# Graph attention layer followed by a three-step gated graph network

A Trainium2 kernel in raw Bass, and a series of changes to it. Each change is traced through the code, then its result is given.

The kernel runs a graph attention layer over 8 batches and then a gated graph network of three steps over the same batches, taken in pairs. Each part gives every engine its own instruction stream: the sync engine issues the DMAs, the tensor engine multiplies and transposes into PSUM, the scalar and vector engines evacuate PSUM and do the pointwise work, and GpSimd computes the power for the normalisations. Operands are split into a high and a low part, and three products stand for each full-precision one. Counting semaphores order everything across engines, with waits written as linear functions of the batch, turn and tile indices. In the gated part `result` holds the residual and output rows of batches 0 to 6, while `last_result`, a view of `hT[0]`, holds those of batch 7.

## The inputs

The reference program's inputs, by name, type and shape:

~~~text
x: float32 [8, 1024, 256]
adj: float32 [1024, 1024]
L0_gnn_W: float32 [256, 256]
L0_gnn_a: float32 [512, 1]
L0_gnn_beta: float32 [1]
L1_gnn_w3_w: float32 [256, 512]
L1_gnn_w3_b: float32 [256]
L1_gnn_u3_w: float32 [256, 256]
L1_gnn_u3_b: float32 [256]
L1_gnn_w4_w: float32 [256, 512]
L1_gnn_w4_b: float32 [256]
L1_gnn_w5_w: float32 [256, 512]
L1_gnn_w5_b: float32 [256]
L1_gnn_u5_w: float32 [256, 256]
L1_gnn_u5_b: float32 [256]
~~~

## The kernel

This version passes the check below. Parts that the changes do not touch are left out, as marked.

~~~python
from contextlib import ExitStack
import concourse.bass as bass
from concourse import mybir
F32 = mybir.dt.float32
F32R = mybir.dt.float32r
ALU = mybir.AluOpType
ACT = mybir.ActivationFunctionType
P = 128
BATCHES, NODES, FEAT = 8, 1024, 256
NT = NODES // P
KC = FEAT // P
HALF = 512
PER_BANK = HALF // P
HALVES = NODES // HALF
W3, U3, W43, W5, U5 = range(5)
SLOPE, EPS = 0.2, 1e-5
LOWEST = -3.0e38
STEPS = 3
GROUP = NT // 2
EXT = FEAT + 2
STORED = 3 * 16
FACTOR = {W3: 1.0, U3: 1.0, W43: 1.0, W5: 1.0, U5: 0.5}
class Shared:
    pass
def f32(ap):
    return ap.bitcast(F32)
def split_products(pairs):
    return [prod for w_hi, w_lo, m_hi, m_lo in pairs for prod in ((w_hi, m_hi), (w_hi, m_lo), (w_lo, m_hi))]
def attention_part(nc, shared, sem, own, x, adj, W, a, beta, gate_weights, biases, x1_out, x1_hi_out, x1_lo_out):
# ... lines 30 to 103 left out
    LAST = BATCHES - 1
    TURNED = [(t, half) for t in range(NT) for half in range(HALVES)]
    for at, gate in ((3, W3), (6, W43), (9, W5), (12, U3), (15, U5)):
        TURNED.insert(at, gate)
    QUOTAS = [2, 2, 3, 3, 3, 3, 3, 2]
    REST_USE = len(TURNED) - QUOTAS[-1]
# ... lines 110 to 114 left out
    XT, ROW = 4, 2
    USES = XT + ROW + NT
    LOS = XT + NT
    def ahead(b, u, it, lead, following, stage):
        if it + lead < NT:
            stage(b, u, it + lead)
        elif following:
            stage(b + 1, 1 - u, it + lead - NT)
# ... lines 123 to 126 left out
    def sync(sp):
# ... lines 128 to 134 left out
        def load_residual(b, wait=True):
            if wait:
                sp.wait_ge(sum_ready, 2 * b)
            sp.dma_start(x_res[:, :, :], x_tiles[b]).then_inc(res_loaded, 16)
        def store(b, g):
            tiles = slice(g * GROUP, (g + 1) * GROUP)
            sp.wait_ge(x1_lo_ready, 2 * b + g + 1)
            for dst, src in ((x1_out, x1[:, :, :]), (x1_hi_out, f32(x1_hi[:, :, :])), (x1_lo_out, f32(x1_lo[:, :, :]))):
                sp.dma_start(dst[b, :, tiles, :], src).then_inc(stored, 16)
# ... lines 144 to 146 left out
        load_x(1)
        load_residual(0, wait=False)
        for n, bias_vector in enumerate(biases):
            sp.dma_start(bias_in[:, n, :], bias_vector.rearrange("(k p) -> p k", p=P), allow_slow_non_contiguous=True).then_inc(bias_loaded, 16)
# ... lines 151 to 155 left out
        w3, w4, w5, u3, u5 = (w.rearrange("(k p) i -> p k i", p=P) for w in gate_weights)
        sp.wait_ge(prep_ready, USES * LAST + XT)
        for dst, src in ((w3_in, w3), (w4_in, w4)):
            sp.dma_start(dst, src).then_inc(wide_loaded, 16)
# ... lines 160 to 163 left out
        load_residual(LAST)
        sp.wait_ge(stored, STORED * 2 + 1)
        sp.wait_ge(turned, TURNED.index(W43) + 1)
        sp.dma_start(f32(shared.state_hi[:, :, :]), x1_hi_out[0]).then_inc(state_loaded, 16)
# ... lines 168 to 172 left out
    def tensor(pe):
        def prep(b, u, r):
            out = prep_bank[r % 2]
            if r >= 2 or not (isinstance(b, int) and b == 0):
                pe.wait_ge(prep_hi, USES * b + r - 1)
                lo = lo_count(r - 2) if r >= 2 else r - 1
                pe.wait_ge(prep_lo, LOS * b + lo)
                if r < 2:
                    pe.wait_ge(beta_h_ready, NT * b + r - 1)
                elif r - 2 >= XT + ROW:
                    pe.wait_ge(beta_h_ready, NT * b + r - 2 - XT - ROW + 1)
            if r < XT:
                if r == 0:
                    pe.wait_ge(x_loaded, 16 * b + 16)
                k, half = divmod(r, HALVES)
                for t in range(PER_BANK):
                    last = nc.tensor.transpose(out[:, t * P:(t + 1) * P],
                                               x_in[:, half * PER_BANK + t, k * P:(k + 1) * P], ident[:, :])
                last.then_inc(prep_ready, 1)
                return
            if r == XT:
                pe.wait_ge(prep_hi, USES * b + XT)
                pe.wait_ge(prep_lo, LOS * b + XT)
            if r < XT + ROW:
                cols = slice((r - XT) * HALF, (r - XT + 1) * HALF)
                prods = split_products([(wa2_hi[:, k, :], wa2_lo[:, k, :], xT_hi[:, k, cols], xT_lo[:, k, cols])
                                        for k in range(KC)])
                dst = out[:, :]
            else:
                cols = slice((r - XT - ROW) * P, (r - XT - ROW + 1) * P)
                prods = split_products([(xT_hi[:, k, cols], xT_lo[:, k, cols], W_hi[:, k, :], W_lo[:, k, :])
                                        for k in range(KC)])
                dst = out[:, 0:EXT]
            for n, (w, m) in enumerate(prods):
                last = nc.tensor.matmul(dst, w, m, start=(n == 0), stop=(n == len(prods) - 1))
            last.then_inc(prep_ready, 1)
# ... lines 209 to 234 left out
        def turn_operand(v, what):
            out = prep_bank[v % 2]
            if v < 2:
                pe.wait_ge(prep_hi, USES * BATCHES)
                pe.wait_ge(prep_lo, LOS * BATCHES)
                pe.wait_ge(beta_h_ready, NT * BATCHES)
# ... lines 241 to 258 left out
            last.then_inc(turned, 1)
        def steps(b, u, its, following):
            for it in its:
                ahead(b, u, it, 1, following, subtract_high)
                if not following and it == NT - 1:
                    pe.wait_ge(rest_ready, 1)
                    pe.wait_ge(turned_hi, REST_USE - 1)
                    nc.tensor.transpose(prep_bank[REST_USE % 2][0:1, 0:P], rest_bits[:, NT:NT + 1], ident[:, :]).then_inc(rest_turned, 1)
                mix(b, u, it)
                ahead(b, u, it, 2, following, turn_probs)
                if following and it < USES // 2:
                    prep(b + 1, 1 - u, 2 * it)
                    prep(b + 1, 1 - u, 2 * it + 1)
                if not following:
                    for v, what in turned_in(it):
                        turn_operand(v, what)
# ... lines 275 to 291 left out
    def scalar(act):
        def prep(b, u, r):
            act.wait_ge(prep_ready, USES * b + r + 1)
            src = prep_bank[r % 2]
            if r < XT:
                k, half = divmod(r, HALVES)
                nc.scalar.activation(xT_hi[:, k, half * HALF:(half + 1) * HALF], src[:, :], ACT.Copy).then_inc(prep_hi, 1)
            elif r < XT + ROW:
                half = r - XT
                nc.scalar.activation(s2_row[u][:, half * HALF:(half + 1) * HALF], src[:, :], ACT.Copy).then_inc(prep_hi, 1)
            else:
                t = r - XT - ROW
                nc.scalar.activation(h_hi[u][:, t, :], src[:, 0:FEAT], ACT.Copy).then_inc(prep_hi, 1)
                nc.scalar.activation(beta_h[u][:, t, :], src[:, 0:FEAT], ACT.Copy, scale=beta_col[:, 0:1]).then_inc(beta_h_ready, 1)
        def score(b, u, it):
            act.wait_ge(prep_hi, USES * b + XT + ROW)
            act.wait_ge(prep_lo, LOS * b + XT + it + 1)
            if started(b, it):
# ... lines 310 to 333 left out
        def operand_hi(v, what):
# ... lines 335 to 339 left out
            else:
                t, half = what
                nc.scalar.activation(adjT_hi[:, half * PER_BANK:(half + 1) * PER_BANK, t * P:(t + 1) * P],
                                     bank.rearrange("p (k n) -> p k n", k=PER_BANK), ACT.Copy).then_inc(turned_hi, 1)
        def steps(b, u, its, following, first=False):
            for it in its:
                ahead(b, u, it, 1, following, low_probs)
                ahead(b, u, it, 4, following, score)
                ahead(b, u, it, 3, following, exponentials)
                if it == 1 and not first:
                    elu_exp(b - 1, 1)
                if it == 5:
                    elu_exp(b, 0)
                ahead(b, u, it, 2, following, high_probs)
                if following and it < USES // 2:
                    prep(b + 1, 1 - u, 2 * it)
                    prep(b + 1, 1 - u, 2 * it + 1)
                if not following:
                    for v, what in turned_in(it):
                        operand_hi(v, what)
# ... lines 360 to 387 left out
    def vector(dve):
        def prep(b, u, r):
            if XT <= r < XT + ROW:
                return
            src = prep_bank[r % 2]
            dve.wait_ge(prep_hi, USES * b + r + 1)
            if r < XT:
                k, half = divmod(r, HALVES)
                cols = slice(half * HALF, (half + 1) * HALF)
                nc.vector.tensor_tensor(xT_lo[:, k, cols], src[:, :], f32(xT_hi[:, k, cols]), ALU.subtract).then_inc(prep_lo, 1)
            else:
                t = r - XT - ROW
                dve.wait_ge(beta_h_ready, NT * b + t + 1)
                nc.vector.tensor_copy(s1[u][:, t:t + 1], src[:, FEAT:FEAT + 1])
                nc.vector.tensor_tensor(h_lo[u][:, t, :], src[:, 0:FEAT], f32(h_hi[u][:, t, :]), ALU.subtract).then_inc(prep_lo, 1)
        def leaky_relu(b, u, it):
            dve.wait_ge(logits_ready, NT * b + it + 1)
            s = logits[it % 2][:, :]
            nc.vector.scalar_tensor_tensor(out=s, in0=s, scalar=SLOPE, in1=s, op0=ALU.mult, op1=ALU.max).then_inc(leaky, 1)
        def mask(b, u, it):
# ... lines 408 to 412 left out
            nc.vector.tensor_scalar(neg_max[:, u, it:it + 1], row_max[:, u, it:it + 1], -1.0, None,
                                    ALU.mult).then_inc(neg_max_ready, 1)
        def invert_sums(b, u, it):
            dve.wait_ge(probs_ready, NT * b + it + 1)
            nc.vector.reciprocal(inv_sum[:, u, it:it + 1], row_sum[:, u, it:it + 1]).then_inc(inv_ready, 1)
        def normalise_mix(b, u, it):
            dve.wait_ge(inv_ready, NT * b + it + 1)
            dve.wait_ge(mix_ready, NT * b + it + 1)
            nc.vector.scalar_tensor_tensor(out=mixed[:, it, :], in0=mix_bank[it % 2][:, 0:FEAT],
                                           scalar=inv_sum[:, u, it:it + 1], in1=beta_h[u][:, it, :],
                                           op0=ALU.mult, op1=ALU.add).then_inc(mixed_ready, 1)
        def negative_part(b, g):
            dve.wait_ge(mixed_ready, NT * b + GROUP * (g + 1))
            nc.vector.tensor_scalar(elu_neg[:, :], mixed[:, g * GROUP:(g + 1) * GROUP, :].rearrange("p t f -> p (t f)"),
                                    0.0, None, ALU.min).then_inc(neg_ready, 1)
        def add_parts(b, g):
            m = mixed[:, g * GROUP:(g + 1) * GROUP, :].rearrange("p t f -> p (t f)")
            dve.wait_ge(neg_exp_ready, 2 * b + g + 1)
            nc.vector.scalar_tensor_tensor(out=m, in0=m, scalar=0.0, in1=elu_neg[:, :],
                                           op0=ALU.max, op1=ALU.add).then_inc(elu_ready, 1)
        def add_residual(b, g):
            m = mixed[:, g * GROUP:(g + 1) * GROUP, :].rearrange("p t f -> p (t f)")
            dve.wait_ge(elu_ready, 2 * b + g + 1)
            dve.wait_ge(res_loaded, 16 * b + 16)
            nc.vector.scalar_tensor_tensor(out=m, in0=m, scalar=-1.0,
                                           in1=x_res[:, g * GROUP:(g + 1) * GROUP, :].rearrange("p t f -> p (t f)"),
                                           op0=ALU.add, op1=ALU.add).then_inc(sum_ready, 1)
        def take_stats(b, g):
# ... lines 441 to 443 left out
            last.then_inc(stats_ready, 1)
        def take_moments(b, g):
            dve.wait_ge(adj_loaded[0], 16)
            dve.wait_ge(stats_ready, 2 * b + g + 1)
            for t in range(GROUP):
                last = nc.vector.bn_aggr(moments[:, g, t, :], stats[:, g, t, :])
            last.then_inc(moments_ready, 1)
        def take_variance(b, g):
            dve.wait_ge(adj_loaded[0], 16)
            dve.wait_ge(moments_ready, 2 * b + g + 1)
            nc.vector.tensor_scalar(var_eps[:, g, :], moments[:, g, :, 1], EPS, None, ALU.add).then_inc(var_ready, 1)
        def normalise(b, g):
            dve.wait_ge(stored, STORED * (2 * b + g) + 1)
            dve.wait_ge(rstd_ready, 2 * b + g + 1)
            for t in range(GROUP):
                last = nc.vector.tensor_scalar(x1[:, t, :], mixed[:, g * GROUP + t, :],
                                               moments[:, g, t, 0:1], rstd[:, g, t:t + 1], ALU.subtract, ALU.mult)
            last.then_inc(x1_ready, 1)
        def high_part(b, g):
            dve.wait_ge(x1_ready, 2 * b + g + 1)
            nc.vector.tensor_copy(x1_hi[:, :, :], x1[:, :, :]).then_inc(x1_hi_ready, 1)
        def gate_sums(what):
            if what == W3:
                dve.wait_ge(wide_loaded, 32)
                for w in (w3_in, w4_in):
                    nc.vector.tensor_tensor(w[:, :, 0:FEAT], w[:, :, 0:FEAT], w[:, :, FEAT:2 * FEAT], ALU.add).then_inc(halves_added, 1)
                dve.wait_ge(halves_added, 2)
                nc.vector.tensor_tensor(gate_in[W43], gate_in[W43], gate_in[W3], ALU.subtract).then_inc(w43_ready, 1)
            if what == W5:
                dve.wait_ge(late_loaded, 48)
# ... lines 474 to 479 left out
        def bias_sums():
# ... lines 481 to 484 left out
            dve.wait_ge(bias_sum, 3)
            nc.vector.tensor_scalar(bias[:, 0:2, :], bias[:, 0:2, :], 0.5, None, ALU.mult).then_inc(bias_sum, 1)
        def beyond_high(t):
            nc.vector.tensor_reduce(rest_bits[:, t:t + 1], adj_rows[:, t, :].bitcast(mybir.dt.uint16)[:, 0::2],
# ... lines 489 to 504 left out
        BEFORE_EARLY = {1: (normalise, 0), 2: (high_part, 0), 3: (take_stats, 1), 4: (take_variance, 1)}
        BEFORE_LATE = {0: (negative_part, 1), 1: (add_parts, 1), 2: (add_residual, 1), 3: (take_moments, 1), 4: (normalise, 1),
                       5: (high_part, 1)}
        OWN_EARLY = {6: add_residual, 7: take_moments}
        OWN_LATE = {4: negative_part, 5: add_parts, 6: take_stats, 7: take_variance}
        def steps(b, u, its, following, first=False):
            for it in its:
                if not following and it:
                    for v, what in turned_in(it - 1):
                        if isinstance(what, int):
                            gate_lo(v, what)
                if following and 1 <= it <= USES // 2:
                    prep(b + 1, 1 - u, 2 * it - 2)
                    prep(b + 1, 1 - u, 2 * it - 1)
                if not first and it in BEFORE_EARLY:
                    stage, g = BEFORE_EARLY[it]
                    stage(b - 1, g)
                if it in OWN_EARLY:
                    OWN_EARLY[it](b, 0)
                if it:
                    invert_sums(b, u, it - 1)
                elif not first:
                    invert_sums(b - 1, 1 - u, NT - 1)
                ahead(b, u, it, 4, following, leaky_relu)
                if it:
                    normalise_mix(b, u, it - 1)
                elif not first:
                    normalise_mix(b - 1, 1 - u, NT - 1)
                ahead(b, u, it, 4, following, mask)
                if not first and it in BEFORE_LATE:
                    stage, g = BEFORE_LATE[it]
                    stage(b - 1, g)
                if it in OWN_LATE:
                    OWN_LATE[it](b, 0)
                if not following:
                    operands(it)
        dve.sem_inc(stored, 1)
        dve.wait_ge(weights_loaded, 48)
        n = 0
        for k in range(KC):
            for c in range(2):
                if n:
                    dve.wait_ge(wa_ready, n)
                nc.vector.tensor_tensor_reduce(wa_scrap, W_ext[:, k, 0:FEAT], a_row[:, c * FEAT:(c + 1) * FEAT], 1.0, 0.0,
                                               ALU.mult, ALU.add, W_ext[:, k, FEAT + c:FEAT + c + 1]).then_inc(wa_ready, 1)
                n += 1
        dve.wait_ge(wa_ready, n)
        nc.vector.tensor_copy(W_hi[:, :, :], W_ext[:, :, :]).then_inc(W_hi_ready, 1)
        dve.wait_ge(W_hi_ready, 1)
        nc.vector.tensor_tensor(W_lo[:, :, :], W_ext[:, :, :], f32(W_hi[:, :, :]), ALU.subtract).then_inc(W_hi_ready, 1)
        dve.wait_ge(W_hi_ready, 2)
        for k in range(KC):
            nc.vector.tensor_copy(wa2_hi[:, k, :], f32(W_hi[:, k, FEAT + 1:EXT]).to_broadcast([P, P]))
            last = nc.vector.tensor_copy(wa2_lo[:, k, :], f32(W_lo[:, k, FEAT + 1:EXT]).to_broadcast([P, P]))
        last.then_inc(W_ready, 1)
        dve.wait_ge(ident_ready, 1)
        nc.vector.tensor_copy(ident_r[:, :], ident[:, :])
        nc.vector.tensor_scalar(minus_ident[:, :], ident[:, :], -1.0, None, ALU.mult).then_inc(minus_ready, 1)
        done = 0
        for it, until in enumerate((8, 9, 11, 14)):
            for r in range(done, until):
                prep(0, 0, r)
            done = until
            leaky_relu(0, 0, it)
            mask(0, 0, it)
        steps(0, 0, range(6), True, first=True)
        with dve.Fori(0, BATCHES // 2 - 1) as pair:
            for u in range(2):
                steps(2 * pair + u, u, range(6, NT), True)
                steps(2 * pair + u + 1, 1 - u, range(6), True)
        steps(BATCHES - 2, 0, range(6, NT), True)
        gate_sums(W3)
        steps(BATCHES - 1, 1, range(NT), False)
        normalise(BATCHES - 1, 0)
        invert_sums(BATCHES - 1, 1, NT - 1)
        normalise_mix(BATCHES - 1, 1, NT - 1)
        negative_part(BATCHES - 1, 1)
        high_part(BATCHES - 1, 0)
        for stage in (add_parts, add_residual, take_stats, take_moments, take_variance, normalise, high_part):
            stage(BATCHES - 1, 1)
    def gpsimd(pool):
        nc.gpsimd.memset(ident[:, :], 0.0).then_inc(ident_zero, 1)
        nc.gpsimd.memset(minus_half[:, :], -0.5).then_inc(ident_zero, 1)
        pool.wait_ge(ident_zero, 2)
        nc.gpsimd.affine_select(out=ident[:, :], in_=ident[:, :], compare_op=ALU.not_equal, fill=1.0, base=0,
                                pattern=[[-1, P]], channel_multiplier=1).then_inc(ident_ready, 1)
        def group(b, g):
            pool.wait_ge(var_ready, 2 * b + g + 1)
            nc.gpsimd.tensor_tensor(rstd[:, g, :], var_eps[:, g, :], minus_half[:, :], ALU.pow).then_inc(rstd_ready, 1)
            pool.wait_ge(x1_hi_ready, 2 * b + g + 1)
            nc.gpsimd.tensor_tensor(x1_lo[:, :, :], x1[:, :, :], f32(x1_hi[:, :, :]), ALU.subtract).then_inc(x1_lo_ready, 1)
        with pool.Fori(0, BATCHES) as b:
            for g in range(2):
                group(b, g)
    return sync, tensor, scalar, vector, gpsimd
def gated_part(nc, shared, sem, own, x1_in, x1_hi_in, x1_lo_in, out):
# ... lines 601 to 608 left out
    aT_hi = own("aT_hi", [P, KC, NODES], F32R)
    aT_lo = own("aT_lo", [P, KC, NODES], F32R)
    hT_hi = [own(f"hT_hi{s}", [P, KC, NODES], F32R) for s in range(2)]
    hT_lo = [own(f"hT_lo{s}", [P, KC, NODES], F32R) for s in range(2)]
    stats = own("out_stats", [P, NT, 6])
    moments = own("out_moments", [P, NT, 2])
    var_eps = own("out_var_eps", [P, NT])
    rstd = own("out_rstd", [P, NT])
    minus_half = own("out_minus_half", [P, NT])
    hT = [adj_rows[:, 2 * s:2 * s + 2, :] for s in range(2)]
    z_tanh = adj_rows[:, 4:6, :]
    result = adj_rows[:, 6:8, :].rearrange("p a (t f) -> p (a t) f", f=FEAT)
    last_result = hT[0].rearrange("p a (t f) -> p (a t) f", f=FEAT)
    x1_stored, state_loaded, residual_loaded, stored = shared.x1_stored, shared.state_loaded, sem("residual_loaded"), sem("out_stored")
    adj_done, aT_hi_ready, aT_lo_ready = sem("adj_done"), sem("aT_hi_ready"), sem("aT_lo_ready")
    first_turned, hT_copied = sem("first_turned"), sem("hT_copied")
    hT_hi_ready = [sem(f"hT_hi_ready{s}") for s in range(2)]
    hT_lo_ready = [sem(f"hT_lo_ready{s}") for s in range(2)]
    z_done, z_ready, r_done, r_ready = sem("z_done"), sem("z_ready"), sem("r_done"), sem("r_ready")
    reset_ready, reset_hi_ready, reset_lo_ready = sem("reset_ready"), sem("reset_hi_ready"), sem("reset_lo_ready")
    cand_done, cand_ready = sem("cand_done"), sem("cand_ready")
    diff_ready, scaled_ready, hT_ready = sem("diff_ready"), sem("scaled_ready"), sem("hT_ready")
    turned_back, h_hi_ready, h_lo_ready = sem("turned_back"), sem("h_hi_ready"), sem("h_lo_ready")
    y_ready, y_stats, y_moments, y_var, y_rstd, y_normal = (
        sem("y_ready"), sem("y_stats"), sem("y_moments"), sem("y_var"), sem("y_rstd"), sem("y_normal"))
    last_loaded, power_ready, adj_turned, adjT_lo_ready = sem("last_loaded"), sem("power_ready"), sem("adj_turned"), sem("adjT_lo_ready")
    PAIRS, TURNS = BATCHES // 2, 2 * STEPS
    out_tiles = out.rearrange("b (t p) f -> b p t f", p=P)
    PIECES = [(c, o) for c in range(HALVES) for o in range(KC)]
    ADJ_TILES = [(t, half_) for t in range(NT) for half_ in range(HALVES)]
    def half(c):
        return slice(c * HALF, (c + 1) * HALF)
    def chunk(k):
        return slice(k * P, (k + 1) * P)
    def sync(sp):
        def load_state(pair, s, wait=True):
            if wait:
                sp.wait_ge(adj_done, 4 * (TURNS * pair + s))
            b = 2 * pair + s
            sp.dma_start(f32(h_hi[:, :, :]), x1_hi_in[b]).then_inc(state_loaded, 16)
            sp.dma_start(f32(h_lo[:, :, :]), x1_lo_in[b]).then_inc(state_loaded, 16)
        def load_residual(b, wait=True):
            if wait:
                sp.wait_ge(stored, 16 * b)
            sp.dma_start(result[:, :, :], x1_in[b]).then_inc(residual_loaded, 16)
        def store(b):
            sp.wait_ge(y_normal, b + 1)
            sp.dma_start(out_tiles[b], result[:, :, :]).then_inc(stored, 16)
        sp.wait_ge(x1_stored, STORED * 2 * BATCHES + 1)
        sp.wait_ge(adj_done, 1)
        load_residual(0, wait=False)
        load_state(0, 1)
        with sp.Fori(0, PAIRS - 1) as pair:
            load_state(pair + 1, 0)
            store(2 * pair)
            load_residual(2 * pair + 1)
            load_state(pair + 1, 1)
            store(2 * pair + 1)
            load_residual(2 * pair + 2)
        sp.wait_ge(turned_back, 4 * (TURNS * PAIRS - 1))
        sp.dma_start(last_result, x1_in[BATCHES - 1]).then_inc(last_loaded, 16)
        store(BATCHES - 2)
        for q in range(4):
            tiles = slice(2 * q, 2 * q + 2)
            sp.wait_ge(y_normal, BATCHES + q)
            sp.dma_start(out_tiles[BATCHES - 1][:, tiles, :], last_result[:, tiles, :]).then_inc(stored, 16)
        sp.wait_ge(stored, 16 * (BATCHES + 3))
    def gpsimd(pool):
        nc.gpsimd.memset(minus_half[:, :], -0.5).then_inc(power_ready, 1)
        pool.wait_ge(power_ready, 1)
        with pool.Fori(0, BATCHES - 1) as b:
            pool.wait_ge(y_var, b + 1)
            nc.gpsimd.tensor_tensor(rstd[:, :], var_eps[:, :], minus_half[:, :], ALU.pow).then_inc(y_rstd, 1)
        for q in range(4):
            tiles = slice(2 * q, 2 * q + 2)
            pool.wait_ge(y_var, BATCHES + q)
            nc.gpsimd.tensor_tensor(rstd[:, tiles], var_eps[:, tiles], minus_half[:, tiles], ALU.pow).then_inc(y_rstd, 1)
    def tensor(pe):
        def network(with_rest):
# ... lines 688 to 710 left out
            def turn_back(n, s, q):
                for t in range(2):
                    for k in range(KC):
                        col = (2 * q + t) * P
                        last = nc.tensor.transpose(lower[q][:, t * FEAT + k * P:t * FEAT + (k + 1) * P],
                                                   hT[s][:, k, col:col + P], ident[:, :])
                last.then_inc(turned_back, 1)
            def gate(bank_, prods, start, stop):
                for i, (w, m) in enumerate(prods):
# ... lines 720 to 725 left out
            def update(n, pair, step, s, c):
                for o in range(KC):
# ... lines 728 to 732 left out
                    pe.wait_ge(aT_lo_ready, 4 * n + 2 * c + 2)
                    gate(upper[q][:, :], weights(W3, o, aT_hi, aT_lo, half(c)), False, True).then_inc(z_done, 1)
            def reset_gate(n, c):
                for o in range(KC):
                    q = 2 * c + o
                    pe.wait_ge(z_ready, 4 * n + q + 1)
                    gate(upper[q][:, :], weights(W43, o, aT_hi, aT_lo, half(c)), False, True).then_inc(r_done, 1)
            def candidate_neighbours(n, back, c):
                for o in range(KC):
                    q = 2 * c + o
                    if back is not None:
                        pe.wait_ge(back[0], back[1] + q + 1)
                    gate(lower[q][:, :], weights(W5, o, aT_hi, aT_lo, half(c)), True, False)
            def candidate_reset(n, c):
                pe.wait_ge(reset_lo_ready, 4 * n + 2 * c + 2)
                for o in range(KC):
                    gate(lower[2 * c + o][:, :], weights(U5, o, reset_hi, reset_lo, slice(0, HALF)), False, True).then_inc(cand_done, 1)
            def turn(pair, j, first=False):
                n = TURNS * pair + j
                step, s = divmod(j, 2)
                if step == 0:
                    pe.wait_ge(state_loaded, 32 * (2 * pair + s + 1))
                else:
                    pe.wait_ge(h_lo_ready, 16 * pair + 4 * (j - 1))
                neighbours(n, pair, step, 0)
                if step == 0:
                    if first:
                        pe.wait_ge(shared.mixed_ready, NT * BATCHES)
                        pe.wait_ge(shared.turned_hi, shared.uses)
                    turn_first(n, pair, s)
                neighbours(n, pair, step, 1)
                back = None
                if not first:
                    pe.wait_ge(hT_ready, 4 * n)
                    back = (y_ready, 8 * pair - 4 if j == 0 else 8 * pair) if j in (0, TURNS - 1) else (h_lo_ready, 16 * pair + 4 * (j - 1))
                def back_half(c):
                    if not first:
                        pe.wait_ge(aT_lo_ready, 4 * n + 2 * c + 2)
                        for q in (2 * c, 2 * c + 1):
                            turn_back(n, 1 - s, q)
                back_half(0)
                update(n, pair, step, s, 0)
                back_half(1)
                update(n, pair, step, s, 1)
                reset_gate(n, 0)
                candidate_neighbours(n, back, 0)
                reset_gate(n, 1)
                candidate_reset(n, 0)
                candidate_neighbours(n, back, 1)
                candidate_reset(n, 1)
# ... lines 783 to 789 left out
            for q in range(4):
                pe.wait_ge(cand_ready, 4 * (TURNS * PAIRS - 1) + q + 1)
                pe.wait_ge(hT_ready, 4 * (TURNS * PAIRS - 1) + 2 * (q // 2) + 2)
                turn_back(TURNS * PAIRS, 1, q)
        def turn_adjacency():
            for v, (t, half_) in enumerate(ADJ_TILES):
                if v >= 4:
                    pe.wait_ge(adjT_lo_ready, v - 3)
                for j in range(PER_BANK):
                    col = half_ * HALF + j * P
                    last = nc.tensor.transpose(lower[v % 4][:, j * P:(j + 1) * P], adj_rows[:, t, col:col + P], ident[:, :])
                last.then_inc(adj_turned, 1)
            pe.wait_ge(adjT_lo_ready, len(ADJ_TILES))
        pe.wait_ge(shared.turned_hi, shared.uses)
        pe.wait_ge(shared.gate_lo_ready, len(gates_lo))
# ... lines 805 to 811 left out
    def scalar(act):
# ... lines 813 to 817 left out
        def first_state(pair, s):
            for q, (c, k) in enumerate(PIECES):
                act.wait_ge(first_turned, 8 * pair + 4 * s + q + 1)
                nc.scalar.activation(hT[s][:, k, half(c)], upper[q][:, :], ACT.Copy).then_inc(hT_copied, 1)
                nc.scalar.activation(hT_hi[s][:, k, half(c)], upper[q][:, :], ACT.Copy).then_inc(hT_hi_ready[s], 1)
        def state_hi(pair, j):
            n = TURNS * pair + j
            for q in range(4):
                act.wait_ge(turned_back, 4 * n - 4 + q + 1)
                nc.scalar.activation(h_hi[:, 2 * q:2 * q + 2, :], lower[q][:, :].rearrange("p (t f) -> p t f", t=2),
                                     ACT.Copy).then_inc(h_hi_ready, 1)
        def update(n, c):
            for o in range(KC):
                q = 2 * c + o
                act.wait_ge(z_done, 4 * n + q + 1)
                nc.scalar.activation(z_tanh[:, o, half(c)], upper[q][:, :], ACT.Tanh, bias=bias[:, 0, o:o + 1],
                                     scale=0.5).then_inc(z_ready, 1)
        def reset_gate(n, c):
            for o in range(KC):
                q = 2 * c + o
                act.wait_ge(r_done, 4 * n + q + 1)
                if c:
                    act.wait_ge(reset_lo_ready, 4 * n + o + 1)
                nc.scalar.activation(reset[:, o, :], upper[q][:, :], ACT.Tanh, bias=bias[:, 1, o:o + 1],
                                     scale=0.5).then_inc(r_ready, 1)
# ... lines 843 to 856 left out
        def new_state_hi(n, s, c):
            for o in range(KC):
                act.wait_ge(hT_ready, 4 * n + 2 * c + o + 1)
                nc.scalar.activation(hT_hi[s][:, o, half(c)], hT[s][:, o, half(c)], ACT.Copy).then_inc(hT_hi_ready[s], 1)
        def turn(pair, j, first=False):
            n = TURNS * pair + j
            step, s = divmod(j, 2)
            neighbours_hi(n, 0)
            if step == 0:
                first_state(pair, s)
            neighbours_hi(n, 1)
            if j not in (0, TURNS - 1):
                state_hi(pair, j)
            update(n, 0)
            update(n, 1)
            reset_gate(n, 0)
            reset_parts(n, 0)
            reset_gate(n, 1)
            candidate(n, 0)
            reset_parts(n, 1)
            if step < STEPS - 1:
                new_state_hi(n, s, 0)
            candidate(n, 1)
            if step < STEPS - 1:
                new_state_hi(n, s, 1)
# ... lines 882 to 888 left out
    def vector(dve):
# ... lines 890 to 895 left out
        def first_state_lo(pair, s):
            for q, (c, k) in enumerate(PIECES):
                dve.wait_ge(hT_hi_ready[s], 4 * STEPS * pair + q + 1)
                nc.vector.tensor_tensor(hT_lo[s][:, k, half(c)], upper[q][:, :], f32(hT_hi[s][:, k, half(c)]),
                                        ALU.subtract).then_inc(hT_lo_ready[s], 1)
        def state_lo(pair, j):
            for q in range(4):
                dve.wait_ge(h_hi_ready, 16 * pair + 4 * (j - 1) + q + 1)
                nc.vector.tensor_tensor(h_lo[:, 2 * q:2 * q + 2, :], lower[q][:, :].rearrange("p (t f) -> p t f", t=2),
                                        f32(h_hi[:, 2 * q:2 * q + 2, :]), ALU.subtract).then_inc(h_lo_ready, 1)
        def reset_gate(n, s, c):
            for o in range(KC):
                q = 2 * c + o
                dve.wait_ge(r_ready, 4 * n + q + 1)
                nc.vector.scalar_tensor_tensor(out=reset[:, o, :], in0=reset[:, o, :], scalar=1.0, in1=hT[s][:, o, half(c)],
                                               op0=ALU.add, op1=ALU.mult).then_inc(reset_ready, 1)
            for o in range(KC):
                q = 2 * c + o
                dve.wait_ge(reset_hi_ready, 4 * n + q + 1)
                nc.vector.tensor_tensor(reset_lo[:, o, :], reset[:, o, :], f32(reset_hi[:, o, :]),
                                        ALU.subtract).then_inc(reset_lo_ready, 1)
        def new_state(n, s, c):
            for o in range(KC):
                q = 2 * c + o
                piece = hT[s][:, o, half(c)]
                dve.wait_ge(cand_ready, 4 * n + q + 1)
                nc.vector.tensor_tensor(cand[:, o, :], cand[:, o, :], piece, ALU.subtract).then_inc(diff_ready, 1)
                dve.wait_ge(diff_ready, 4 * n + q + 1)
                nc.vector.scalar_tensor_tensor(out=cand[:, o, :], in0=z_tanh[:, o, half(c)], scalar=1.0, in1=cand[:, o, :],
                                               op0=ALU.add, op1=ALU.mult).then_inc(scaled_ready, 1)
                dve.wait_ge(scaled_ready, 4 * n + q + 1)
                nc.vector.scalar_tensor_tensor(out=piece, in0=cand[:, o, :], scalar=0.5, in1=piece,
                                               op0=ALU.mult, op1=ALU.add).then_inc(hT_ready, 1)
        def new_state_lo(pair, step, s, c):
            for o in range(KC):
                dve.wait_ge(hT_hi_ready[s], 4 * (STEPS * pair + step + 1) + 2 * c + o + 1)
                nc.vector.tensor_tensor(hT_lo[s][:, o, half(c)], hT[s][:, o, half(c)], f32(hT_hi[s][:, o, half(c)]),
                                        ALU.subtract).then_inc(hT_lo_ready[s], 1)
        def add_residual(back, result):
            for q in range(4):
                tiles = slice(2 * q, 2 * q + 2)
                dve.wait_ge(turned_back, back + q + 1)
                nc.vector.tensor_tensor(result[:, tiles, :], lower[q][:, :].rearrange("p (t f) -> p t f", t=2),
                                        result[:, tiles, :], ALU.add).then_inc(y_ready, 1)
        def result_norm(b):
            for q in range(4):
                dve.wait_ge(y_ready, 4 * b + q + 1)
                for t in range(2):
                    last = nc.vector.bn_stats(stats[:, 2 * q + t, :], result[:, 2 * q + t, :])
                last.then_inc(y_stats, 1)
            dve.wait_ge(power_ready, 1)
            dve.wait_ge(y_stats, 4 * b + 4)
            for t in range(NT):
                last = nc.vector.bn_aggr(moments[:, t, :], stats[:, t, :])
            last.then_inc(y_moments, 1)
            dve.wait_ge(y_moments, b + 1)
            nc.vector.tensor_scalar(var_eps[:, :], moments[:, :, 1], EPS, None, ALU.add).then_inc(y_var, 1)
        def result_scale(b):
            dve.wait_ge(y_rstd, b + 1)
            for t in range(NT):
                last = nc.vector.tensor_scalar(result[:, t, :], result[:, t, :], moments[:, t, 0:1], rstd[:, t:t + 1],
                                               ALU.subtract, ALU.mult)
            last.then_inc(y_normal, 1)
        def turn(pair, j, first=False):
            n = TURNS * pair + j
            step, s = divmod(j, 2)
            b = None if first else 2 * pair - 1 if j == 0 else 2 * pair if j == TURNS - 1 else None
            neighbours_lo(n, 0)
            if step == 0:
                first_state_lo(pair, s)
            neighbours_lo(n, 1)
            if b is not None:
                dve.wait_ge(residual_loaded, 16 * b + 16)
                add_residual(4 * n - 4, result)
            elif not first:
                state_lo(pair, j)
            if b is not None:
                result_norm(b)
            reset_gate(n, s, 0)
            if b is not None:
                result_scale(b)
            reset_gate(n, s, 1)
            new_state(n, s, 0)
            if step < STEPS - 1:
                new_state_lo(pair, step, s, 0)
            new_state(n, s, 1)
            if step < STEPS - 1:
                new_state_lo(pair, step, s, 1)
        dve.wait_ge(shared.rest_known, 1)
        rest = dve.value_load(adj_rest[0:1, 0:1].bitcast(mybir.dt.int32))
        with dve.If(rest != 0):
            dve.wait_ge(x1_stored, STORED * 2 * BATCHES + 1)
            for v, (t, half_) in enumerate(ADJ_TILES):
                blocks, cols = slice(half_ * PER_BANK, (half_ + 1) * PER_BANK), slice(t * P, (t + 1) * P)
                dve.wait_ge(adj_turned, v + 1)
                nc.vector.tensor_tensor(adjT_lo[:, blocks, cols], lower[v % 4][:, :].rearrange("p (k n) -> p k n", k=PER_BANK),
                                        f32(adjT_hi[:, blocks, cols]), ALU.subtract).then_inc(adjT_lo_ready, 1)
        turn(0, 0, first=True)
        with dve.Fori(0, PAIRS - 1) as pair:
            for j in range(1, TURNS):
                turn(pair, j)
            turn(pair + 1, 0)
        for j in range(1, TURNS):
            turn(PAIRS - 1, j)
        dve.wait_ge(last_loaded, 16)
        add_residual(4 * (TURNS * PAIRS) - 4, last_result)
        for q in range(4):
            dve.wait_ge(y_ready, 4 * (BATCHES - 1) + q + 1)
            for t in (2 * q, 2 * q + 1):
                last = nc.vector.bn_stats(stats[:, t, :], last_result[:, t, :])
            last.then_inc(y_stats, 1)
            dve.wait_ge(y_stats, 4 * (BATCHES - 1) + q + 1)
            for t in (2 * q, 2 * q + 1):
                last = nc.vector.bn_aggr(moments[:, t, :], stats[:, t, :])
            last.then_inc(y_moments, 1)
            dve.wait_ge(y_moments, BATCHES + q)
            nc.vector.tensor_scalar(var_eps[:, 2 * q:2 * q + 2], moments[:, 2 * q:2 * q + 2, 1], EPS, None, ALU.add).then_inc(y_var, 1)
        for q in range(4):
            dve.wait_ge(y_rstd, BATCHES + q)
            for t in (2 * q, 2 * q + 1):
                last = nc.vector.tensor_scalar(last_result[:, t, :], last_result[:, t, :], moments[:, t, 0:1], rstd[:, t:t + 1],
                                               ALU.subtract, ALU.mult)
            last.then_inc(y_normal, 1)
    return sync, tensor, scalar, vector, gpsimd
def graph_network(nc, x, adj, W, a, beta, w3_w, w3_b, u3_w, u3_b, w4_w, w4_b, w5_w, w5_b, u5_w, u5_b, out):
    shape = [BATCHES, P, NT, FEAT]
    x1 = [nc.dram_tensor(name, shape, F32, kind="Internal").ap() for name in ("x1_rows", "x1_hi_rows", "x1_lo_rows")]
    with ExitStack() as ctx:
        def sb(name, shape, dt=F32):
            return ctx.enter_context(nc.sbuf_tensor(name, shape, dt))
        def sem(name):
            return ctx.enter_context(nc.semaphore(name))
        shared = Shared()
# ... lines 1029 to 1034 left out
        shared.lower = [ctx.enter_context(nc.psum_tensor(f"lower{k}", [P, HALF], F32)) for k in range(4)]
        shared.upper = [ctx.enter_context(nc.psum_tensor(f"upper{k}", [P, HALF], F32)) for k in range(4)]
# ... lines 1037 to 1040 left out
        with ExitStack() as first:
            def own(name, shape, dt=F32):
                return first.enter_context(nc.sbuf_tensor(name, shape, dt))
# ... lines 1044 to 1068 left out
_INS = ['x', 'adj', 'L0_gnn_W', 'L0_gnn_a', 'L0_gnn_beta', 'L1_gnn_w3_w', 'L1_gnn_w3_b', 'L1_gnn_u3_w', 'L1_gnn_u3_b',
        'L1_gnn_w4_w', 'L1_gnn_w4_b', 'L1_gnn_w5_w', 'L1_gnn_w5_b', 'L1_gnn_u5_w', 'L1_gnn_u5_b']
_OUTS = [((8, 1024, 256), 'float32')]
def kernel(**inputs):
# ... lines 1073 to 1078 left out
    for name in _INS:
        a = _np.ascontiguousarray(inputs[name])
        arrays[f"in_{name}_dram"] = a
        args.append(nc.dram_tensor(f"in_{name}_dram", a.shape, _mybir.dt.from_np(a.dtype), kind="ExternalInput").ap())
    for i, (shape, dtype) in enumerate(_OUTS):
        dt = _mybir.dt.from_np(_np.dtype(dtype))
        args.append(nc.dram_tensor(f"out_{i}_dram", shape, dt, kind="ExternalOutput").ap())
# ... lines 1086 to 1090 left out
~~~

## The check

Each version is built for the chip and then run in the instruction-level simulator with its race detector on. The run must end, and the outputs must be finite and agree with the reference within bounds. A version can fail by a data race (a PSUM bank conflict among them), a semaphore race, a deadlock, NaN or inf, wrong values, a read of memory that it has not written, or a refusal by the build. The simulator fills memory that was never written with NaN and refuses most reads of bytes that still belong to an earlier tile.

## Change 1, to the kernel above

~~~diff
--- before.py
+++ after.py
@@ -618,7 +618,6 @@
     hT = [adj_rows[:, 2 * s:2 * s + 2, :] for s in range(2)]
     z_tanh = adj_rows[:, 4:6, :]
     result = adj_rows[:, 6:8, :].rearrange("p a (t f) -> p (a t) f", f=FEAT)
-    last_result = hT[0].rearrange("p a (t f) -> p (a t) f", f=FEAT)
     x1_stored, state_loaded, residual_loaded, stored = shared.x1_stored, shared.state_loaded, sem("residual_loaded"), sem("out_stored")
     adj_done, aT_hi_ready, aT_lo_ready = sem("adj_done"), sem("aT_hi_ready"), sem("aT_lo_ready")
     first_turned, hT_copied = sem("first_turned"), sem("hT_copied")
@@ -631,7 +630,7 @@
     turned_back, h_hi_ready, h_lo_ready = sem("turned_back"), sem("h_hi_ready"), sem("h_lo_ready")
     y_ready, y_stats, y_moments, y_var, y_rstd, y_normal = (
         sem("y_ready"), sem("y_stats"), sem("y_moments"), sem("y_var"), sem("y_rstd"), sem("y_normal"))
-    last_loaded, power_ready, adj_turned, adjT_lo_ready = sem("last_loaded"), sem("power_ready"), sem("adj_turned"), sem("adjT_lo_ready")
+    power_ready, adj_turned, adjT_lo_ready = sem("power_ready"), sem("adj_turned"), sem("adjT_lo_ready")
     PAIRS, TURNS = BATCHES // 2, 2 * STEPS
     out_tiles = out.rearrange("b (t p) f -> b p t f", p=P)
     PIECES = [(c, o) for c in range(HALVES) for o in range(KC)]
@@ -665,13 +664,12 @@
             load_state(pair + 1, 1)
             store(2 * pair + 1)
             load_residual(2 * pair + 2)
-        sp.wait_ge(turned_back, 4 * (TURNS * PAIRS - 1))
-        sp.dma_start(last_result, x1_in[BATCHES - 1]).then_inc(last_loaded, 16)
         store(BATCHES - 2)
+        load_residual(BATCHES - 1)
         for q in range(4):
             tiles = slice(2 * q, 2 * q + 2)
             sp.wait_ge(y_normal, BATCHES + q)
-            sp.dma_start(out_tiles[BATCHES - 1][:, tiles, :], last_result[:, tiles, :]).then_inc(stored, 16)
+            sp.dma_start(out_tiles[BATCHES - 1][:, tiles, :], result[:, tiles, :]).then_inc(stored, 16)
         sp.wait_ge(stored, 16 * (BATCHES + 3))
     def gpsimd(pool):
         nc.gpsimd.memset(minus_half[:, :], -0.5).then_inc(power_ready, 1)
@@ -931,7 +929,8 @@
                 dve.wait_ge(hT_hi_ready[s], 4 * (STEPS * pair + step + 1) + 2 * c + o + 1)
                 nc.vector.tensor_tensor(hT_lo[s][:, o, half(c)], hT[s][:, o, half(c)], f32(hT_hi[s][:, o, half(c)]),
                                         ALU.subtract).then_inc(hT_lo_ready[s], 1)
-        def add_residual(back, result):
+        def add_residual(b, back):
+            dve.wait_ge(residual_loaded, 16 * b + 16)
             for q in range(4):
                 tiles = slice(2 * q, 2 * q + 2)
                 dve.wait_ge(turned_back, back + q + 1)
@@ -965,15 +964,12 @@
                 first_state_lo(pair, s)
             neighbours_lo(n, 1)
             if b is not None:
-                dve.wait_ge(residual_loaded, 16 * b + 16)
-                add_residual(4 * n - 4, result)
+                add_residual(b, 4 * n - 4)
             elif not first:
                 state_lo(pair, j)
+            reset_gate(n, s, 0)
             if b is not None:
                 result_norm(b)
-            reset_gate(n, s, 0)
-            if b is not None:
-                result_scale(b)
             reset_gate(n, s, 1)
             new_state(n, s, 0)
             if step < STEPS - 1:
@@ -981,6 +977,8 @@
             new_state(n, s, 1)
             if step < STEPS - 1:
                 new_state_lo(pair, step, s, 1)
+            if b is not None:
+                result_scale(b)
         dve.wait_ge(shared.rest_known, 1)
         rest = dve.value_load(adj_rest[0:1, 0:1].bitcast(mybir.dt.int32))
         with dve.If(rest != 0):
@@ -997,12 +995,11 @@
             turn(pair + 1, 0)
         for j in range(1, TURNS):
             turn(PAIRS - 1, j)
-        dve.wait_ge(last_loaded, 16)
-        add_residual(4 * (TURNS * PAIRS) - 4, last_result)
+        add_residual(BATCHES - 1, 4 * (TURNS * PAIRS) - 4)
         for q in range(4):
             dve.wait_ge(y_ready, 4 * (BATCHES - 1) + q + 1)
             for t in (2 * q, 2 * q + 1):
-                last = nc.vector.bn_stats(stats[:, t, :], last_result[:, t, :])
+                last = nc.vector.bn_stats(stats[:, t, :], result[:, t, :])
             last.then_inc(y_stats, 1)
             dve.wait_ge(y_stats, 4 * (BATCHES - 1) + q + 1)
             for t in (2 * q, 2 * q + 1):
@@ -1013,7 +1010,7 @@
         for q in range(4):
             dve.wait_ge(y_rstd, BATCHES + q)
             for t in (2 * q, 2 * q + 1):
-                last = nc.vector.tensor_scalar(last_result[:, t, :], last_result[:, t, :], moments[:, t, 0:1], rstd[:, t:t + 1],
+                last = nc.vector.tensor_scalar(result[:, t, :], result[:, t, :], moments[:, t, 0:1], rstd[:, t:t + 1],
                                                ALU.subtract, ALU.mult)
             last.then_inc(y_normal, 1)
     return sync, tensor, scalar, vector, gpsimd
~~~

The change keeps the last batch's residual and output in `result` instead of `last_result`, and moves `result_norm` and `result_scale` later in `turn`. Two things are to be checked: whether `load_residual(BATCHES - 1)` writes `result` only after batch `BATCHES - 2` has been stored from it, and whether `y_normal` from the moved `result_scale` lets `store` and `load_residual` proceed before the next `add_residual` needs `residual_loaded`.

`stored` gains 16 per store. The loop over `PAIRS - 1` pairs stores batches 0 to 5 and `store(BATCHES - 2)` stores batch 6, so seven stores make 112. `load_residual(BATCHES - 1)` waits for `16 * b` with b at 7, the same 112. The Trainium skill's page "DMA: Bandwidth & Descriptors" says that the full count means all data landed, so `result` has been read out before the load writes it. Eight loads then bring `residual_loaded` to 128, which the last `add_residual` waits for.

Within one `turn`, batch b keeps the order `add_residual`, `result_norm`, `result_scale`. `add_residual` still precedes both `reset_gate` calls, so the tensor engine gets its `y_ready` counts. `result_scale(b)` needs `y_rstd` at b + 1, which GpSimd raises after `y_var`, and it sets `y_normal` to b + 1. `store(b)` waits for exactly that, and `load_residual(b + 1)` is the next sync call. The next `add_residual` stands in a later `turn` or in the tail, behind this `result_scale`. The four final stores find `y_normal` at 8 to 11.

Verdict: it passes the check.

Result: the version passed the check.

## Change 2, to the kernel above

~~~diff
--- before.py
+++ after.py
@@ -666,7 +666,7 @@
             store(2 * pair + 1)
             load_residual(2 * pair + 2)
         sp.wait_ge(turned_back, 4 * (TURNS * PAIRS - 1))
-        sp.dma_start(last_result, x1_in[BATCHES - 1]).then_inc(last_loaded, 16)
+        sp.dma_start(last_result, x1_in[BATCHES - 1]).then_inc(residual_loaded, 16)
         store(BATCHES - 2)
         for q in range(4):
             tiles = slice(2 * q, 2 * q + 2)
~~~

The change makes the DMA that fills `last_result` increment `residual_loaded` instead of `last_loaded`. Two things are to be checked: whether every wait on `residual_loaded` is still met only by the load of its own batch into `result`, and whether `last_loaded` reaches the 16 that the vector engine waits for before the final `add_residual`.

For b above 0, `load_residual(b)` waits for `stored` at `16 * b`, which follows `store(b - 1)`, `y_normal` at b and so the vector engine's wait for batch b - 1. Seven loads, of batches 0 to 6, bring `residual_loaded` to 112, the value that `turn(PAIRS - 1, 5)` waits for with b at 6. The changed DMA takes it from 112 to 128, behind `sp.wait_ge(turned_back, 4 * (TURNS * PAIRS - 1))`, a count of 92. The tensor engine reaches 92 in `back_half(1)` of that turn, before its `candidate_neighbours` waits on `y_ready`, and `y_ready` is what follows the wait for 112. Nothing orders the wait before the new increment.

Both loads can therefore be in flight on one semaphore. The Trainium skill's page "DMA: Bandwidth & Descriptors" says that early engine completions of the second can fill the count of the first, so the wait for 112 can pass before batch 6's residual has landed: a semaphore race.

The diff also takes from `last_loaded` the increment for `dve.wait_ge(last_loaded, 16)`. That wait stands after all turns, so the race in the last turn is met first.

Verdict: it fails with a semaphore race.

Result: the version failed with a semaphore race.

~~~text
SemaphoreRace: SP (I-225) increments semaphore 160:residual_loaded from 112 to 128 and is not ordered after DVE (I-12885)'s wait for it >= 112, which can be met by SP (I-221) (incremented it to 112) and also by this update: on hardware the wait may pass after either.
~~~

## Change 3, to the kernel above

~~~diff
--- before.py
+++ after.py
@@ -1002,7 +1002,7 @@
         for q in range(4):
             dve.wait_ge(y_ready, 4 * (BATCHES - 1) + q + 1)
             for t in (2 * q, 2 * q + 1):
-                last = nc.vector.bn_stats(stats[:, t, :], last_result[:, t, :])
+                last = nc.vector.bn_stats(stats[:, t, :], result[:, t, :])
             last.then_inc(y_stats, 1)
             dve.wait_ge(y_stats, 4 * (BATCHES - 1) + q + 1)
             for t in (2 * q, 2 * q + 1):
@@ -1013,7 +1013,7 @@
         for q in range(4):
             dve.wait_ge(y_rstd, BATCHES + q)
             for t in (2 * q, 2 * q + 1):
-                last = nc.vector.tensor_scalar(last_result[:, t, :], last_result[:, t, :], moments[:, t, 0:1], rstd[:, t:t + 1],
+                last = nc.vector.tensor_scalar(result[:, t, :], result[:, t, :], moments[:, t, 0:1], rstd[:, t:t + 1],
                                                ALU.subtract, ALU.mult)
             last.then_inc(y_normal, 1)
     return sync, tensor, scalar, vector, gpsimd
~~~

The change makes the last batch's `bn_stats` read `result` and its final `tensor_scalar` read and write `result`, in place of `last_result`. Two things are to be checked: whether `store(BATCHES - 2)` has finished reading `result` before that `tensor_scalar` writes it, and whether `last_result` holds the last batch's normalised rows when the sync engine stores it.

`store(BATCHES - 2)` reads all of `result` by DMA after `y_normal` reaches 7, and its completion takes `stored` from 96 to 112. The vector engine's latest tie to `stored` is its wait for `residual_loaded` at 112 with b at 6, because `load_residual(6)` waits for `stored` at 96. Its wait for `last_loaded` adds nothing: that DMA is issued ahead of `store(BATCHES - 2)`. The final `tensor_scalar` waits for `y_rstd` at 8, which GpSimd raises from `y_var`, which the vector engine raises itself. No line in that chain waits for `stored` at 112, so the first write to `result[:, 0, :]` may land while the store still reads those bytes. This is a data race.

`last_result` receives the residual load and then `add_residual`'s sums. The scaling now goes to `result`, and the sync engine still stores `last_result`, so unnormalised sums would go out for batch 7. That second fault shows only when outputs are compared. The unordered write is met earlier, when the vector engine issues it.

Verdict: it fails with a data race.

Result: the version failed with a data race.

~~~text
RaceCondition: Single-core race (core 0)
WRITE(adj_rows) without proper synchronization with prior op READ(adj_rows) that updates out_stored to 112, but this WRITE only waited on out_stored >= 96. The prior op is SDMA packets on HWDGE queue of SP (qSPDynamicHW) engines 0,1,2,3,4,5,6,7,8,9,10,11,12,13,14,15 (#115 on engine 0).
Prior Instruction I-227 :  SP DMACopy wait:S[y_normal]>=7 out=[dt.float32@out_0_dram_set+1572864:[[256, 128], [32768, 8], [1, 256]]] in=[dt.float32@adj_rows_set+6144:[[8192, 128], [256, 8], [1, 256]]] queue=qSPDynamicHW mode=Copy oob_is_err=True cce_op=AluOpType.bypass single_packet=False ant_dge_precooked=True  update:S[out_stored]+=16
[cut]
~~~
